# A change to a kernel

A Trainium2 kernel in raw Bass. Each change is traced through the code before it is run; then its result is given, and at the end why.

## The inputs

From the reference program:

~~~python
kernel_name = 'mk_gps_d1_gnn_r32_6f88d7'
~~~

The reference program's inputs, by name, type and shape:

~~~text
x: float32 [625, 256]
src: int32 [20625]
dst: int32 [20625]
edge_attr_64: float32 [20625, 64]
L0_gnn_Wn: float32 [3, 256, 256]
L0_gnn_bn: float32 [3, 256]
L0_gnn_We: float32 [3, 64, 256]
L0_gnn_be: float32 [3, 256]
L0_gnn_Wc: float32 [3, 512, 256]
L0_gnn_bc: float32 [3, 256]
L0_gnn_gamma: float32 [3, 256]
L0_gnn_beta: float32 [3, 256]
L0_mix_t: float32 [4]
L0_mix_w_qkv: float32 [256, 384]
L0_mix_mem_kv: float32 [2, 4, 32, 4]
L0_mix_w_out: float32 [128, 256]
L0_mix_b_out: float32 [256]
L0_mix_g_out: float32 [256]
L0_mix_g_pre: float32 [256]
L0_ffn_w1s: float32 [255, 256]
L0_ffn_b1s: float32 [255]
L0_ffn_w2s: float32 [255, 256, 256]
L0_ffn_b2s: float32 [255, 256]
~~~

## The kernel

This version passes the check below. Parts that the changes do not touch are left out, as marked.

~~~python
import numpy as np
import concourse.bass as bass
from concourse import mybir
from contextlib import ExitStack
F32 = mybir.dt.float32
BF16 = mybir.dt.bfloat16
F16 = mybir.dt.float16
I32 = mybir.dt.int32
ALU = mybir.AluOpType
ACT = mybir.ActivationFunctionType
AX = mybir.AxisListType
N = 625
D = 256
TP = 128
NT = 5
R = NT * TP
LAST = N - 4 * TP
DE = 64
EP = 125
EC = 5
NG = 20625 // (EP * EC)
RB = 8
ERB, ERG = 4, 3
WD = 25
NWD = 25
JW = WD * NT
E_AT, E_STEP = 3202, 191
NL = 3
H, DH, MEM = 4, 32, 4
HID = H * DH
LEVELS = 8
NODES = 2 ** LEVELS - 1
LEAVES = 2 ** (LEVELS - 1)
WIN = 128
NW = 5
RING = 32
PAIRS = RING // 2
NLHS = 3
EPS_LN = 1e-5
EPS_NORM = 1e-12
SORTED = range(1, LEVELS)
UNITS = [0] + [2 ** l + NW - 1 for l in SORTED]
BASE = [sum(UNITS[:l]) for l in range(LEVELS + 1)]
U = BASE[-1]
COLS = [slice(BASE[l], BASE[l + 1]) for l in range(LEVELS)]
HALF = ((0, 512), (512, R))
class Chain:
    def __init__(self, eng, sem):
        self.eng, self.sem, self.n = eng, sem, 0
    def __call__(self, ins):
        ins.then_inc(self.sem, 1)
        self.n += 1
    def wait(self):
        self.eng.wait_ge(self.sem, self.n)
def rows(i):
    return TP if i < NT - 1 else LAST
def graph_layer(nc, x, src, dst, edge, Wn, bn, We, be, Wc, bc, gamma, beta, w_qkv, mem_kv, w_out, b_out, g_out,
                g_pre, w1s, b1s, w2s, b2s, out):
    ctx = ExitStack()
    with ctx:
        def sem(name):
            return ctx.enter_context(nc.semaphore(name))
        def sb(name, shape, dt=F32):
            return ctx.enter_context(nc.sbuf_tensor(name, shape, dt))
        def part(region, at, p, *dims):
            n = int(np.prod(dims))
            names = "abcd"[:len(dims)]
            flat = region[0:p, at:at + n]
            if len(dims) == 1:
                return flat
            return flat.rearrange(f"p ({' '.join(names)}) -> p {' '.join(names)}", **dict(zip(names, dims)))
        def part16(region, at, p, dt, *dims):
            n = int(np.prod(dims))
            names = "abcd"[:len(dims)]
            flat = region[0:p, at:at + n // 2].bitcast(dt)
            if len(dims) == 1:
                return flat
            return flat.rearrange(f"p ({' '.join(names)}) -> p {' '.join(names)}", **dict(zip(names, dims)))
# ... lines 79 to 95 left out
        zeros_b = sb("zeros_b", [128, 512], BF16)
        below = sb("below", [128, 128], BF16)
        iota = sb("iota", [128, R], F16)
        row0 = sb("row0", [128, 1])
        kk = sb("kk", [128, U])
        mkv = sb("mkv", [HID, 2, MEM])
        mkvT = sb("mkvT", [MEM, 2, HID])
        thr = sb("thr", [NG, 28])
        lim = sb("lim", [NG, 2])
        cmp_i = sb("cmp_i", [NG, 2, 28])
        tw = sb("tw", [NG, 2, 2])
        tl = sb("tl", [NG, 5])
        over = sb("over", [NG, 4])
        tab_row = sb("tab_row", [1, 5, NG])
        tab_e = sb("tab_e", [1, 2, NG], I32)
        tab_any = sb("tab_any", [1, 1], I32)
        anyf = sb("anyf", [1, 1])
        idxT = sb("idxT", [EP, 3, EC, NG])
        stats = sb("stats", [128, NT, 6])
        mv = sb("mv", [128, NT, 2])
        rv = sb("rv", [128, 2, NT])
        rstd = sb("rstd", [128, NT])
        cnt = sb("cnt", [128, NT])
        rc = sb("rc", [128, NT])
        rch = sb("rch", [128, NT])
        cols = sb("cols", [128, NT, LEVELS])
        colp = sb("colp", [128, NT, LEVELS, 3], BF16)
        colr = sb("colr", [128, NT, LEVELS])
        rank_low = sb("rank_low", [128, NT])
        rank = sb("rank", [128, NT])
        rowid = sb("rowid", [128, NW])
        F4 = sb("F4", [128, LEVELS, NW - 1])
        nid = sb("nid", [128, U])
        lhs = sb("lhs", [128, NLHS, 2, WIN])
        reg_q = sb("reg_q", [128, 11740])
        reg_r = sb("reg_r", [128, 25768])
        reg_m = sb("reg_m", [128, 1218])
        bcr = part(reg_m, 0, 1, NL, D)
        vrow = part(reg_m, 768, 13, D)
        bd = part(reg_m, 1024, HID, HID)
        e65 = part(reg_m, 1152, 1, 66)
        er = part(reg_q, 0, EP, ERB * ERG, 2, EC * DE)
        qkv = part(reg_q, 7680, 128, NT, 3 * HID)
        qT = part(reg_q, 9600, HID, R)
        small = reg_q[:, 10240:11740]
        jhot = part16(reg_r, 0, EP, BF16, RB * EC, 2, 128)
        dhot = part16(reg_r, 5120, EP, BF16, RB * EC, 2 * TP)
        bhot = part16(reg_r, 10240, EP, BF16, RB * EC, 128)
        elo = part(reg_r, 12800, EP, RB, EC, 66)
        iota_w = part16(reg_r, 15440, 128, F16, NWD, 128)
        wn = part(reg_r, 17040, 128, 2, NL, D)
        wc = part(reg_r, 18576, 128, 4, NL, D)
        we = part(reg_r, 21648, DE, NL, D)
        wq = part(reg_r, 22416, 128, 2, 3 * HID)
        wo = part(reg_r, 23184, HID, D)
        w1 = part(reg_r, 23440, 128, 2, D)
        WnT = part(reg_r, 23952, 128, 2, 2, D)
        lhs_e = part(reg_r, 24976, 128, 2, NL, 66)
        lhs_n = part(reg_r, 25372, 128, 2, NL, 66)
        idxi = reg_r[0:NG, 5120:5120 + 2 * N].bitcast(I32).rearrange("p (j e) -> p j e", j=2)
        src_hi = reg_r[0:NG, 6370:6370 + N].bitcast(I32)
        idxf = part(reg_r, 6995, NG, 3, N)
        dst_f = part(reg_r, 8870, NG, N)
        wide_j = part16(reg_r, 0, EP, BF16, EC, NWD, 128)
        wide_d = part16(reg_r, 8000, EP, BF16, EC, R)
        wide_b = part16(reg_r, 9600, EP, BF16, EC, 128)
        key_all = part(reg_r, 9920, EP, 2, EC, NG)
        key_old = part(reg_r, 10250, EP, 2, EC, NG)
        bases = part(reg_r, 10580, EP, 2, NG)
        row_b = part(reg_r, 10646, 1, 2, NG)
        AT = part(reg_q, 0, 128, NT, R)
        sq = part(reg_q, 7680, 128, NT, D)
        z2 = part(reg_q, 3200, 128, NT, D)
        xhat = part(reg_q, 4480, 128, NT, D)
        y = part(reg_q, 5760, 128, NT, D)
        ET = part(reg_q, 7680, 66, R)
        rc_row = part(reg_q, 8320, 128, R)
        steps = part(reg_r, 17040, 128, NWD, 128)
        diag = part(reg_q, 8960, 128, NT, TP)
        E_sb = part(reg_q, 9600, 128, NT, 66)
        xf = part(reg_q, 10240, 128, NT, D)
        logit = part(reg_q, 0, 128, NT, 256)
        gw = part(reg_q, 1280, 128, NT, 256)
        path = part(reg_q, 3200, 128, NT, 256)
        root = part(reg_q, 4480, 128, NT, D)
        xp = part16(reg_r, 17040, 128, BF16, 3, NT, D)
        Pm = part16(reg_r, 18960, 128, BF16, NT, R)
        rb = part(reg_r, 20560, 128, NT, LEAVES)
        leafb = part16(reg_r, 21200, 128, BF16, NT, LEAVES)
        under = part16(reg_r, 21520, 128, BF16, NT, LEAVES)
        G4 = part(reg_r, 21840, 128, NW - 1, LEAVES)
        cmp = part(reg_r, 22352, 128, U, NW - 1)
        pos = part(reg_r, 23488, 128, NT, 256)
        xin_flat = xin[:, :, :].rearrange("p t d -> p (t d)")
        sel = xin_flat[0:3 * LEVELS, 0:512].bitcast(BF16).rearrange("p (q r) -> p q r", q=LEVELS)
        first = part(xin_flat, 512, 1, 2, U)
        W12_flat = W12[:, :, :, :].rearrange("p k l d -> p (k l d)")
        gwT = part(W12_flat, 0, 128, 2, R)
        xsT = part(W12_flat, 1280, 128, 2, R)
        leaf_rows = W12_flat[0:3 * LEVELS, 2560:2880].bitcast(BF16)
        win = part(reg_r, 24768, 128, U)
        pre = part(reg_r, 25050, 128, LEAVES)
        tab_pe = reg_m[0:1, 0:2 * U].bitcast(I32).rearrange("p (f u) -> p f u", f=2)
        tab_v = reg_m[0:1, 2 * U:3 * U].bitcast(I32)
        slotf = reg_m[0:1, 3 * U:4 * U].bitcast(I32)
        ring = part(reg_r, 0, 128, PAIRS, 2 * 2 * D)
        ring_flat = reg_r[:, 0:RING * 2 * D]
        xs = part(reg_q, 7680, 128, 2, 3 * R)
        nrow = reg_q[:, 0:3 * R].bitcast(I32)
        nleaf = reg_q[:, 3 * R:4 * R].bitcast(I32)
        PmT = part(reg_r, 17040, 128, NW, R)
        rank_row = part(reg_r, 20560, 128, R)
        rdiag = part(reg_r, 21200, 128, NT, TP)
        os_ = part(reg_q, 3200, 128, NW, D)
        fin = part(reg_q, 4480, 128, NT, D)
        ps = ctx.enter_context(nc.psum_tensor("ps", [128, 8, 512], F32))
        ps_flat = ps[:, :, :].rearrange("p b c -> p (b c)")
        in_idx, in_x, in_vec, in_we, in_bc, in_wq, in_mkv, in_wo, in_w1s, in_late = (
            sem(n) for n in ("in_idx", "in_x", "in_vec", "in_we", "in_bc", "in_wq", "in_mkv", "in_wo", "in_w1s",
                             "in_late"))
        in_w = [sem(f"in_w{l}") for l in range(NL)]
        in_er = [sem(f"in_er{b}") for b in range(ERB)]
        in_ring = [sem(f"in_ring{b}") for b in range(PAIRS)]
        s_out = sem("stored")
        v_chain, s_chain, g_chain = sem("v_chain"), sem("s_chain"), sem("g_chain")
        x_pad, made = sem("x_pad"), sem("made")
        MADE = {n: i + 1 for i, n in enumerate((
            "ident", "lhs", "e65", "ones", "thr", "iota", "iota_w", "below", "row0", "kk", "ones_b", "zeros_b", "bd",
            "lo_ones"))}
        idx_ready, p_idx, idx_T, tabs_e = sem("idx_ready"), sem("p_idx"), sem("idx_T"), sem("tabs_e")
        p_vec, lhs_cols, p_we, s_we = sem("p_vec"), sem("lhs_cols"), sem("p_we"), sem("s_we")
        p_wnT, s_wnT, p_raug, s_raug, p_w12, s_w12 = (sem(n) for n in (
            "p_wnT", "s_wnT", "p_raug", "s_raug", "p_w12", "s_w12"))
        var_r, s_rstd, xn_ready, p_xnT, s_hT, wq_ready = (sem(n) for n in (
            "var_r", "s_rstd", "xn_ready", "p_xnT", "s_hT", "wq_ready"))
        ss_ready, s_nrm, s16_ready, p_qkv, s_qkv = (sem(n) for n in ("ss_ready", "s_nrm", "s16_ready", "p_qkv", "s_qkv"))
        p_att, v_mkv, v_km, v_sub, s_exp = (sem(n) for n in ("p_att", "v_mkv", "v_km", "v_sub", "s_exp"))
        P_ATT = {n: i + 1 for i, n in enumerate(("mkv", "kT", "kmax", "context", "sums", "qT", "values"))}
# ... lines 234 to 250 left out
        p_sort, s_sort, p_rows, s_rows, p_spread, spread_read, xs_ready = (sem(n) for n in (
            "p_sort", "s_sort", "p_rows", "s_rows", "p_spread", "spread_read", "xs_ready"))
        lhs_full, used = sem("lhs_full"), sem("used")
        rdiag_ready, p_rr, s_rr, g_PmT, os_ready, p_fin, fin_ready = (sem(n) for n in (
            "rdiag_ready", "p_rr", "s_rr", "g_PmT", "os_ready", "p_fin", "fin_ready"))
        def high(ap):
            return ap.bitcast(BF16)[:, 1::2]
        def node_pair(n):
            return (n - 1) // 2
        def loads_of(p):
            return (in_ring[p % PAIRS], 16 * (p // PAIRS + 1))
        def er_loaded(g):
            b = g // ERG
            return (in_er[b % ERB], 32 * (b // ERB + 1))
        def registers(ap, engine, top):
            _, values = nc.values_load_multi_w_load_instructions(
                ap, engines=[engine], min_val=0, max_val=top,
                skip_runtime_bounds_check_because="tables of columns that are clamped where they are made")
            return values
        block = ctx.enter_context(nc.Block())
        def edge_block(e, b):
            g0, n = b * ERG, min(ERG, NG - b * ERG)
            s0 = (b % ERB) * ERG
            frm = edge[g0 * EC * EP:(g0 + n) * EC * EP, :].rearrange("(g p c) f -> p g (c f)", p=EP, c=EC)
            e.dma_start(er[0:112, s0:s0 + n, 0, :], frm[0:112]).then_inc(in_er[b % ERB], 16)
            e.dma_start(er[112:EP, s0:s0 + n, 0, :], frm[112:EP]).then_inc(in_er[b % ERB], 16)
        @block.sync
        def _(e):
# ... lines 279 to 301 left out
            e.wait_ge(tabs_e, 1)
            (again,) = registers(tab_any[0:1, 0:1], mybir.EngineType.SP, 1)
            e.wait_ge(edge_done, NG)
            with e.If(again > 0):
                with e.Fori(0, NG) as g:
                    e.wait_ge(w_done, g + 1)
                    frm = edge.rearrange("(g p c) f -> g p (c f)", p=EP, c=EC)
                    e.dma_start(er[0:112, 0:1, 0, :], frm[bass.ds(g, 1), 0:112, :].rearrange("g p f -> p g f")).then_inc(w_in, 16)
                    e.dma_start(er[112:EP, 0:1, 0, :], frm[bass.ds(g, 1), 112:EP, :].rearrange("g p f -> p g f")).then_inc(w_in, 16)
            def pair(p):
                e.dma_start(ring[:, p % PAIRS, :].rearrange("p (n c) -> p n c", n=2),
                            w2s[1 + 2 * p:3 + 2 * p].rearrange("n (p k) d -> p n (k d)", p=128)
                            ).then_inc(in_ring[p % PAIRS], 16)
            e.wait_ge(edges_end, 1)
            e.wait_ge(s_w1T, 1)
            for p in range((NODES - 1) // 2):
                if p >= PAIRS:
                    last = 2 * (p - PAIRS) + 2
                    l = (last + 1).bit_length() - 1
                    e.wait_ge(used, BASE[l] + last - (2 ** l - 1) + NW)
                pair(p)
            out_v = out[0:4 * TP, :].rearrange("(t p) d -> p t d", p=TP)
# ... lines 324 to 331 left out
        def _(e):
# ... lines 333 to 337 left out
            e.affine_select(out=ident[:, :], in_=ident[:, :], compare_op=ALU.not_equal, fill=1.0, base=0,
                            pattern=[[-1, 128]], channel_multiplier=1).then_inc(made, 1)
            c(e.memset(lhs_e, 0.0))
            e.memset(lhs_n, 0.0).then_inc(made, 1)
            c(e.memset(e65, 0.0))
            c.wait()
            e.memset(e65[:, 65:66], 1.0).then_inc(made, 1)
            e.memset(ones[:, :], 1.0).then_inc(made, 1)
            c(e.iota(thr[:, 0:24], [[WD, 24]], base=WD, channel_multiplier=0, allow_small_or_imprecise_dtypes=True))
            e.iota(thr[:, 24:28], [[TP, 4]], base=TP, channel_multiplier=0,
                   allow_small_or_imprecise_dtypes=True).then_inc(made, 1)
            e.iota(iota[:, :], [[1, R]], base=0, channel_multiplier=0,
                   allow_small_or_imprecise_dtypes=True).then_inc(made, 1)
            e.iota(iota_w, [[JW, NWD], [1, 128]], base=-1600, channel_multiplier=0,
                   allow_small_or_imprecise_dtypes=True).then_inc(made, 1)
            c(e.memset(below[:, :], 1.0))
            c.wait()
            e.affine_select(out=below[:, :], in_=below[:, :], compare_op=ALU.is_gt, fill=0.0, base=0,
                            pattern=[[1, 128]], channel_multiplier=-1).then_inc(made, 1)
            e.iota(row0[:, :], [[0, 1]], base=0, channel_multiplier=1,
                   allow_small_or_imprecise_dtypes=True).then_inc(made, 1)
            for l in SORTED:
                ins = e.iota(kk[:, COLS[l]], [[1, UNITS[l]]], base=0, channel_multiplier=0,
# ... lines 361 to 363 left out
                else:
                    ins.then_inc(made, 1)
            e.memset(ones_b[:, :], 1.0).then_inc(made, 1)
            e.memset(zeros_b[:, :], 0.0).then_inc(made, 1)
            c(e.memset(bd, 0.0))
            c.wait()
            for h in range(H):
# ... lines 371 to 374 left out
                else:
                    ins.then_inc(made, 1)
            e.wait_ge(made, MADE["bd"])
            c(e.memset(elo[:, :, :, 65:66], 0.0))
            e.memset(elo[:, :, :, 64:65], 1.0).then_inc(made, 1)
            def split(g):
                s = g % (ERB * ERG)
                e.wait_ge(*er_loaded(g))
                c(e.tensor_tensor(er[:, s, 1, :], er[:, s, 0, :], high(er[:, s, 0, :]), ALU.subtract))
                if g >= RB:
                    e.wait_ge(edge_done, g - RB + 1)
                c.wait()
                e.tensor_tensor(elo[:, g % RB, :, 0:DE], er[:, s, 1, :].rearrange("p (c f) -> p c f", c=EC),
                                high(er[:, s, 1, :]).rearrange("p (c f) -> p c f", c=EC),
                                ALU.subtract).then_inc(e_split, 1)
# ... lines 390 to 440 left out
            for w in range(NW):
                e.tensor_scalar(PmT[:, w, :], rank_row, rowid[:, w:w + 1], None, ALU.is_equal).then_inc(g_PmT, 1)
        @block.scalar
        def _(e):
# ... lines 445 to 448 left out
            e.dma_start(xin[112:LAST, NT - 1, :], x[4 * TP + 112:N, :]).then_inc(in_x, 16)
            e.dma_start(vrow[12:13, :], g_pre.unsqueeze(0)).then_inc(in_vec, 16)
            for r, v in enumerate((bn, be, gamma, beta)):
                e.dma_start(vrow[3 * r:3 * r + 3, :], v).then_inc(in_vec, 16)
            e.dma_start(wq, w_qkv.rearrange("(k p) d -> p k d", p=128)).then_inc(in_wq, 16)
            e.dma_start(mkv[:, :, :], mem_kv.rearrange("s h d m -> (h d) s m")).then_inc(in_mkv, 16)
            e.dma_start(bcr, bc.unsqueeze(0)).then_inc(in_bc, 16)
            def joint_hots(g):
                if g == 0:
                    e.wait_ge(idx_T, 1)
                    e.wait_ge(made, MADE["iota_w"])
                if g >= RB:
                    e.wait_ge(edge_done, g - RB + 1)
                for q in range(EC):
                    ins = e.activation(jhot[:, (g % RB) * EC + q, :, 0:JW + 1], iota_w[0:EP, 0:2, 0:JW + 1], ACT.Sign,
                                       scale=-1.0, bias=idxT[:, 1, q, g:g + 1])
                ins.then_inc(hot_j, 1)
            def combined(l):
                e.wait_ge(p_wnT, l + 1)
                e.copy(WnT[:, l % 2, :, :], ps[:, 6, :].rearrange("p (f k) -> p f k", f=2)).then_inc(s_wnT, 1)
                e.wait_ge(p_raug, l + 1)
                e.copy(rhs_aug[:, l, :], ps[0:66, 7, 0:D]).then_inc(s_raug, 1)
                for k in range(2):
                    e.wait_ge(p_w12, 2 * l + k + 1)
                    e.copy(W12[:, k, l, :], ps[:, 5, :]).then_inc(s_w12, 1)
            e.wait_ge(made, MADE["lhs"])
            e.wait_ge(p_we, 1)
            e.copy(lhs_e[:, :, :, 0:DE].rearrange("p f l c -> p l f c"),
# ... lines 477 to 532 left out
                def relu(i):
                    e.wait_ge(l_t, l * NT + i + 1)
                    for k in range(2):
                        ins = e.activation(hT[:, k, i * TP:(i + 1) * TP], ps[:, 5 + i % 3, k * TP:(k + 1) * TP], ACT.Relu,
                                           bias=vecT[:, k, 9 + l:10 + l], scale=vecT[:, k, 6 + l:7 + l])
                        if k == 0:
                            c(ins)
                        else:
                            ins.then_inc(l_hT, 1)
# ... lines 542 to 576 left out
            for i in range(NT):
                e.wait_ge(p_b2, min(i // 2 * 2 + 2, NT))
                e.copy(root[:, i, :], ps[:, 5 + i // 2, (i % 2) * D:(i % 2 + 1) * D]).then_inc(s_b2, 1)
            def sorted_tokens(m):
                k, (c0, c1) = m // 2, HALF[m % 2]
                e.wait_ge(p_sort, m + 1)
                e.copy(xsT[:, k, c0:c1], ps[:, (0, 1, 2, 7)[m], 0:c1 - c0]).then_inc(s_sort, 1)
# ... lines 584 to 593 left out
            e.wait_ge(used, U)
            e.copy(os_[:, 0:2, :], ps_flat[:, 0:2 * D].rearrange("p (w d) -> p w d", w=2)).then_inc(os_ready, 1)
        @block.vector
        def _(e):
# ... lines 598 to 606 left out
            c(e.scalar_tensor_tensor(out=idxf[:, 1, :], in0=dst_f, scalar=float(NT), in1=src_hi, op0=ALU.mult,
                                     op1=ALU.add))
            e.wait_ge(made, MADE["thr"])
            c.wait()
            for m in range(2):
# ... lines 612 to 649 left out
            c.wait()
            e.wait_ge(made, MADE["lhs"])
            c(e.tensor_tensor(lhs_e[:, :, :, DE:DE + 1].rearrange("p k l o -> p k (l o)"), vecT[:, :, 0:3], vecT[:, :, 3:6],
                              ALU.add))
# ... lines 654 to 656 left out
            for k in range(2):
                e.tensor_scalar(wq[:, k, :], wq[:, k, :], vecT[:, k, 12:13], None, ALU.mult).then_inc(wq_ready, 1)
            e.wait_ge(s_nrm, 1)
            c(e.tensor_scalar(small[:, 16:16 + NT], small[:, 16:16 + NT], EPS_NORM, float(1.0 / np.sqrt(D)), ALU.max,
# ... lines 661 to 671 left out
            def edge_hots(g):
                if g == 0:
                    e.wait_ge(idx_T, 1)
                    e.wait_ge(made, MADE["iota"])
                if g >= RB:
                    e.wait_ge(edge_done, g - RB + 1)
# ... lines 678 to 698 left out
            c.wait()
            e.tensor_scalar(small[:, 40:168], ident[:, :], km[:, 3:4], None, ALU.mult).then_inc(v_km, 1)
            qv = qkv[:, :, 0:HID].rearrange("p t (h d) -> p t h d", h=H)
            qs = small[:, 176:176 + NT * H]
# ... lines 703 to 722 left out
            edge_hots(4)
            e.wait_ge(made, MADE["bd"])
            e.wait_ge(p_att, P_ATT["sums"])
            e.tensor_tensor(small[:, 340:340 + HID], ps[:, 0, 0:HID], bd, ALU.mult).then_inc(v_ctx, 1)
# ... lines 727 to 729 left out
            e.wait_ge(v_ctx, 2)
            e.tensor_scalar(small[:, 480:480 + D], ps[:, 2, 0:D], small[:, 330:331], None, ALU.mult).then_inc(v_cw, 1)
            e.wait_ge(in_wo, 48)
            e.wait_ge(g_xx, 1)
# ... lines 734 to 789 left out
            c.wait()
            c(e.tensor_scalar(rch[:, :], rc[:, :], 0.5, None, ALU.mult))
            c.wait()
            e.tensor_tensor(diag, ident[:, :].unsqueeze(1).broadcast_to([128, NT, TP]),
                            rch[:, :].unsqueeze(2).broadcast_to([128, NT, TP]), ALU.mult).then_inc(rc_diag, 1)
            c(e.memset(E_sb[:, :, DE + 1:DE + 2], 1.0))
            e.tensor_tensor(E_sb[:, :, 0:DE + 1], E_sb[:, :, 0:DE + 1],
                            rc[:, :].unsqueeze(2).broadcast_to([128, NT, DE + 1]), ALU.mult).then_inc(E_ready, 1)
            c(e.memset(AT[:, :, N:R], 0.0))
            def count_window(q):
                n = min(4, NWD - 4 * q)
                of = steps[:, 4 * q:4 * q + n, :]
                if q < 6:
                    e.wait_ge(s_steps, q + 1)
                to = AT[:, :, 4 * q * WD:(4 * q + n) * WD].rearrange("p a (w d) -> p w d a", w=n)
                e.tensor_tensor(to, of[:, :, 0:JW].rearrange("p w (d a) -> p w d a", a=NT),
                                of[:, :, 1:JW + 1].rearrange("p w (d a) -> p w d a", a=NT),
                                ALU.subtract).then_inc(at_diff, 1)
            def scale_window(q):
                w = slice(4 * q * WD, min(4 * (q + 1) * WD, N))
                n = w.stop - w.start
                e.wait_ge(at_diff, q + 1)
                e.tensor_tensor(AT[:, :, w], AT[:, :, w], rc_row[:, w].unsqueeze(1).broadcast_to([128, NT, n]),
                                ALU.mult).then_inc(at_ready_v, 1)
            for q in range(7):
# ... lines 815 to 818 left out
            def layer_tile(l, i):
# ... lines 820 to 824 left out
                c.wait()
                c(e.tensor_scalar(rv[:, 0, i:i + 1], mv[:, i, 1:2], EPS_LN, None, ALU.add))
                c.wait()
                e.reciprocal(rv[:, 1, i:i + 1], rv[:, 0, i:i + 1]).then_inc(l_r, 1)
# ... lines 829 to 836 left out
            def tile_end(i):
                e.wait_ge(g_y, i + 1)
                e.scalar_tensor_tensor(out=acc[:, i, :], in0=y[:, i, :], scalar=0.0, in1=acc[:, i, :], op0=ALU.max,
                                       op1=ALU.add).then_inc(x1_ready, 1)
                e.wait_ge(x1_ready, i + 1)
                c(e.bn_stats(stats[:, i, :], acc[:, i, :]))
            def norm_end(i0, i1):
                c.wait()
                for i in range(i0, i1):
                    c(e.bn_aggr(mv[:, i, :], stats[:, i, :]))
                c.wait()
                c(e.tensor_scalar(rv[:, 0, i0:i1], mv[:, i0:i1, 1], EPS_LN, None, ALU.add))
                c.wait()
                e.reciprocal(rv[:, 1, i0:i1], rv[:, 0, i0:i1]).then_inc(l_r, 1)
                e.wait_ge(l_sq, NL * NT + (1 if i0 == 0 else 2))
                for i in range(i0, i1):
                    e.tensor_scalar(xf[:, i, :], acc[:, i, :], mv[:, i, 0:1], rstd[:, i:i + 1], ALU.subtract,
                                    ALU.mult).then_inc(xn_ready, 1)
# ... lines 855 to 865 left out
            e.wait_ge(lg_ready, NT)
            c(e.tensor_scalar(pos[:, :, 0:NODES], logit[:, :, 0:NODES], 0.0, None, ALU.is_gt))
            c(e.memset(path[:, :, 0:1], 1.0))
            for l in range(LEVELS - 1):
# ... lines 870 to 876 left out
                if l < LEVELS - 2:
                    c(ins)
                else:
                    ins.then_inc(path_ready, 1)
            leafm = path[:, :, LEAVES - 1:NODES]
            e.wait_ge(path_ready, 1)
            c(e.tensor_tensor(rb, leafm, iota[:, 0:LEAVES].unsqueeze(1).broadcast_to([128, NT, LEAVES]), ALU.mult))
            c.wait()
            c(e.tensor_reduce(out=cols[:, :, 0], in_=rb, axis=AX.X, op=ALU.add))
            c.wait()
            for i in range(NT):
                e.tensor_scalar(under[:, i, :], iota[:, 0:LEAVES], cols[:, i, 0:1], None,
                                ALU.is_gt).then_inc(under_ready, 1)
            e.wait_ge(p_pre, 1)
            e.tensor_copy(pre, ps[:, 2, 0:LEAVES]).then_inc(v_pre, 1)
            e.wait_ge(v_pre, 1)
            c(e.tensor_tensor(rb, leafm, pre.unsqueeze(1).broadcast_to([128, NT, LEAVES]), ALU.mult))
            c.wait()
            c(e.tensor_reduce(out=rank_low[:, :], in_=rb, axis=AX.X, op=ALU.add))
# ... lines 896 to 902 left out
            e.tensor_tensor(rank[:, :], rank[:, :], rank_low[:, :], ALU.add).then_inc(v_rank, 1)
            e.wait_ge(v_rank, 1)
            for i in range(NT):
                e.tensor_scalar(Pm[:, i, :], iota[:, :], rank[:, i:i + 1], None, ALU.is_equal).then_inc(v_Pm, 1)
            e.wait_ge(g_gw, 1)
            for l in SORTED:
                c(e.tensor_reduce(out=cols[:, :, l], in_=gw[:, :, 2 ** l - 1:2 ** (l + 1) - 1], axis=AX.X, op=ALU.add))
            c.wait()
            c(e.tensor_copy(colp[:, :, :, 0], cols[:, :, :]))
            c.wait()
            c(e.tensor_tensor(colr[:, :, :], cols[:, :, :], colp[:, :, :, 0], ALU.subtract))
            c.wait()
            c(e.tensor_copy(colp[:, :, :, 1], colr[:, :, :]))
            c.wait()
            e.tensor_tensor(colp[:, :, :, 2], colr[:, :, :], colp[:, :, :, 1], ALU.subtract).then_inc(colp_ready, 1)
            for w in range(1, NW):
                c(e.tensor_scalar(G4[:, w - 1, :], pre, float(w * WIN), None, ALU.is_le))
            c.wait()
            for l in SORTED:
                c(e.tensor_reduce(out=F4[:, l, :], in_=G4[:, :, LEAVES >> l::LEAVES >> l], axis=AX.X, op=ALU.add))
            c.wait()
            for w in range(1, NW):
                c(e.tensor_scalar(F4[:, 1:, w - 1], F4[:, 1:, w - 1], float(w), None, ALU.add))
            e.wait_ge(made, MADE["kk"])
            c.wait()
            for l in SORTED:
                c(e.tensor_tensor(cmp[:, COLS[l], :], kk[:, COLS[l]].unsqueeze(2).broadcast_to([128, UNITS[l], NW - 1]),
                                  F4[:, l, :].unsqueeze(1).broadcast_to([128, UNITS[l], NW - 1]), ALU.is_ge))
            c.wait()
            c(e.tensor_reduce(out=win, in_=cmp, axis=AX.X, op=ALU.add))
            c.wait()
            c(e.tensor_tensor(nid[:, :], kk[:, :], win, ALU.subtract))
            e.wait_ge(first_ready, 1)
            c(e.scalar_tensor_tensor(out=tab_v, in0=win[0:1, :], scalar=float(WIN), in1=first[:, 0, :], op0=ALU.mult,
                                     op1=ALU.add))
            c(e.tensor_scalar(tab_pe[:, 0, :], win[0:1, :], float(D), None, ALU.mult))
            c.wait()
            c(e.tensor_tensor(slotf, nid[0:1, :], first[:, 1, :], ALU.add))
            c.wait()
            e.tensor_scalar(tab_pe[:, 1, :], slotf, RING - 1, 9, ALU.bitwise_and,
                            ALU.logical_shift_left).then_inc(tabs_u, 1)
            e.wait_ge(p_spread, 1)
            e.wait_ge(s_gwT, NT)
            for n, (c0, c1) in enumerate(HALF):
                ins = e.tensor_copy(nleaf[:, c0:c1], ps[:, 3 + n, 0:c1 - c0])
                if n == 0:
                    c(ins)
                else:
                    ins.then_inc(spread_read, 1)
            e.wait_ge(spread_read, 1)
            e.wait_ge(s_sort, 4)
            e.wait_ge(tabs_u, 1)
            c.wait()
            def level_rows(l):
                b = l % 3
                c(e.tensor_scalar(nrow[:, b * R:(b + 1) * R], nleaf, LEVELS - 1 - l, None, ALU.logical_shift_right))
                e.wait_ge(p_spread, l + 1)
                for n, (c0, c1) in enumerate(HALF):
                    ins = e.tensor_tensor(xs[:, :, b * R + c0:b * R + c1], xsT[:, :, c0:c1],
                                          ps[:, (3, 5)[l % 2] + n, 0:c1 - c0].unsqueeze(1).broadcast_to([128, 2, c1 - c0]),
                                          ALU.mult)
                    if n == 0:
                        c(ins)
                    else:
                        ins.then_inc(spread_read, 1)
            level_rows(1)
            for l in SORTED:
                e.wait_ge(spread_read, l + 1)
                c.wait()
                for k in range(UNITS[l]):
                    u = BASE[l] + k
                    if u % 6 == 0:
                        offs = registers(tab_v[0:1, u:min(u + 6, U)], mybir.EngineType.DVE, 2 * R + 4 * WIN)
                    if u >= NLHS:
                        e.wait_ge(used, u - NLHS + 1)
                    e.scalar_tensor_tensor(out=lhs[:, u % NLHS, :, :],
                                           in0=nrow[:, bass.ds(offs[u % 6], WIN)].unsqueeze(1).broadcast_to([128, 2, WIN]),
                                           scalar=nid[:, u:u + 1], in1=xs[:, :, bass.ds(offs[u % 6], WIN)],
                                           op0=ALU.is_equal, op1=ALU.mult).then_inc(lhs_full, 1)
                    if k == 2 and l < LEVELS - 1:
                        level_rows(l + 1)
                    if k == 8 and l == LEVELS - 1:
                        e.tensor_tensor(rdiag, ident[:, :].unsqueeze(1).broadcast_to([128, NT, TP]),
                                        rank[:, :].unsqueeze(2).broadcast_to([128, NT, TP]), ALU.mult
                                        ).then_inc(rdiag_ready, 1)
            e.wait_ge(used, U)
            e.tensor_copy(os_[:, 2:, :], ps_flat[:, 2 * D:NW * D].rearrange("p (w d) -> p w d", w=NW - 2)
                          ).then_inc(os_ready, 1)
            e.wait_ge(g_acc, 2)
            for i in range(NT):
                e.wait_ge(p_fin, i + 1)
                e.tensor_tensor(fin[:, i, :], ps[:, 3 + i, 0:D], acc[:, i, :], ALU.add).then_inc(fin_ready, 1)
        @block.tensor
        def _(e):
            def mm(to, lhsT, rhs, start, stop):
                return e.matmul(to, lhsT, rhs, start=start, stop=stop, skip_group_check=True)
            def tr(to, frm, k):
                return e.transpose(to, frm, ident[0:k, 0:k])
            e.wait_ge(made, MADE["ident"])
            e.wait_ge(in_we, 16)
            for l in range(NL):
                for f in range(2):
                    ins = tr(ps[:, 7, (l * 2 + f) * DE:(l * 2 + f + 1) * DE], we[:, l, f * 128:(f + 1) * 128], DE)
            ins.then_inc(p_we, 1)
            e.wait_ge(in_vec, 80)
            for k in range(2):
                ins = tr(ps[:, 6, k * 13:(k + 1) * 13], vrow[:, k * 128:(k + 1) * 128], 13)
            ins.then_inc(p_vec, 1)
            e.wait_ge(idx_ready, 1)
            for j in range(3):
                for q in range(EC):
# ... lines 1014 to 1025 left out
            def combine(l):
                e.wait_ge(in_w[l], 32)
                if l == 0:
                    e.wait_ge(lhs_cols, 1)
                    e.wait_ge(s_we, 1)
                    e.wait_ge(in_bc, 16)
                    e.wait_ge(made, MADE["e65"])
                else:
                    e.wait_ge(s_wnT, l)
                    e.wait_ge(s_raug, l)
# ... lines 1036 to 1068 left out
            for i in range(NT):
                e.wait_ge(s_qkv, i + 1)
                to = ps[:, 2, i * TP:(i + 1) * TP] if i < 4 else ps[:, 3, 0:LAST]
                ins = tr(to, qkv[0:rows(i), i, HID:2 * HID], rows(i))
            ins.then_inc(p_att, 1)
            combine(1)
            e.wait_ge(v_km, 1)
            e.wait_ge(made, MADE["ones"])
            mm(ps[:, 4, 0:HID], ones[:, :], small[:, 40:168], True, True).then_inc(p_att, 1)
            e.wait_ge(s_exp, 3)
# ... lines 1079 to 1087 left out
            for i in range(NT):
                to = ps[:, 3, i * TP:(i + 1) * TP] if i < 4 else ps[:, 4, 0:TP]
                ins = tr(to, qkv[:, i, 0:HID], 128)
            ins.then_inc(p_att, 1)
# ... lines 1092 to 1103 left out
            for i in range(NT):
                if i >= 2:
                    e.wait_ge(v_mo, i - 1)
                mm(ps[:, i % 2, 0:D], qT[:, i * TP:(i + 1) * TP], small[:, 480:480 + D], True, True).then_inc(p_mo, 1)
            e.wait_ge(made, MADE["zeros_b"])
            e.wait_ge(s_w12, 2 * NL)
            e.wait_ge(s_raug, NL)
            e.wait_ge(s_w1T, 1)
            e.wait_ge(v_mo, NT)
            e.wait_ge(made, MADE["lo_ones"])
            for b in range(8):
                mm(ps[:, b, :], zeros_b[:, 0:128], zeros_b[:, :], True, True)
            for g in range(NG):
                if g % 3 == 0:
                    at_ws = registers(tab_e[0:1, 0, g:g + 3], mybir.EngineType.PE, (NWD - 2) * 128)
                    at_es = registers(tab_e[0:1, 1, g:g + 3], mybir.EngineType.PE, E_AT + (NT - 2) * E_STEP)
                at_w, at_e = at_ws[g % 3], at_es[g % 3]
                s, se = g % RB, g % (ERB * ERG)
                e.wait_ge(hot_d, g + 1)
                e.wait_ge(e_split, g + 1)
                for q in range(EC):
                    f = slice(q * DE, (q + 1) * DE)
                    for t in range(2):
                        lhsT = dhot[:, s * EC + q, t * TP:(t + 1) * TP]
                        two = ps_flat[:, bass.ds(at_e + t * E_STEP, 130)].rearrange("p (j c) -> p j c", j=2)
                        mm(two[:, :, 0:DE], lhsT, er[:, se, :, f].bitcast(BF16)[:, :, 1::2], False, False)
                        mm(ps_flat[:, bass.ds(at_e + t * E_STEP, DE + 1)], lhsT, high(elo[:, s, q, 0:DE + 1]), False, False)
                e.wait_ge(hot_b, g + 1)
                e.wait_ge(hot_j, g + 1)
# ... lines 1133 to 1160 left out
            def h_w2(l, tiles):
                for i in tiles:
                    if l == 0:
                        e.wait_ge(s_steps, i + 1)
                    else:
                        e.wait_ge(l_hT, (l - 1) * NT + i + 1)
                    for k in range(2):
                        ins = mm(ps[:, i, 0:D], hT[:, k, i * TP:(i + 1) * TP], W12[:, k, l, D:2 * D], k == 0, k == 1)
                    ins.then_inc(l_z2, 1)
# ... lines 1170 to 1175 left out
            for i in range(NT):
                to = ps[0:66, 7, i * TP:(i + 1) * TP] if i < 4 else ps[0:66, 6, 384:384 + TP]
                ins = tr(to, E_sb[:, i, :], 128)
            ins.then_inc(p_ET, 1)
            for l in range(NL):
                def back(i):
                    e.wait_ge(l_xh, l * NT + i + 1)
                    if i >= 3:
                        e.wait_ge(l_hT, l * NT + i - 2)
                    for k in range(2):
                        ins = tr(ps[:, 5 + i % 3, k * TP:(k + 1) * TP], xhat[:, i, k * 128:(k + 1) * 128], 128)
                    ins.then_inc(l_t, 1)
# ... lines 1188 to 1227 left out
            ins.then_inc(p_root, 1)
            e.wait_ge(made, MADE["ones_b"])
            e.wait_ge(s_leafb, 1)
            for i in range(NT):
                to = ps[:, 3, i * LEAVES:(i + 1) * LEAVES] if i < 4 else ps[:, 4, 0:LEAVES]
                for j in range(i):
                    mm(to, ones_b[:, :], leafb[:, j, :], j == 0, False)
# ... lines 1235 to 1252 left out
            def sort_tokens(m):
                k, (c0, c1) = m // 2, HALF[m % 2]
                for q in range(3):
                    for i in range(NT):
                        ins = mm(ps[:, (0, 1, 2, 7)[m], 0:c1 - c0], xp[:, q, i, k::2], Pm[:, i, c0:c1],
                                 q == 0 and i == 0, q == 2 and i == NT - 1)
                ins.then_inc(p_sort, 1)
            e.wait_ge(v_Pm, NT)
            e.wait_ge(x_rest, 2)
            e.wait_ge(s_gwT, NT)
            sort_tokens(0)
            sort_tokens(1)
            e.wait_ge(colp_ready, 1)
            e.wait_ge(s_b2, NT)
            for n, (c0, c1) in enumerate(HALF):
                for i in range(NT):
                    ins = mm(ps[0:3 * LEVELS, 5 + n, 0:c1 - c0], colp[:, i, :, :].rearrange("p q r -> p (q r)"),
                             Pm[:, i, c0:c1], i == 0, i == NT - 1)
            ins.then_inc(p_rows, 1)
            e.wait_ge(v_pre, 1)
            sort_tokens(2)
            sort_tokens(3)
            def spread(l):
                if l >= 2:
                    e.wait_ge(spread_read, l - 1)
                for n, (c0, c1) in enumerate(HALF):
                    ins = mm(ps[:, (3, 5)[l % 2] + n, 0:c1 - c0], sel[:, l, :], leaf_rows[:, c0:c1], True, True)
                ins.then_inc(p_spread, 1)
            e.wait_ge(s_rows, 1)
            e.wait_ge(sel_ready, 1)
            e.wait_ge(v_rank, 1)
            spread(0)
            spread(1)
            e.wait_ge(s_sort, 4)
            for b in range(3):
                mm(ps[:, b, :], zeros_b[:, 0:128], zeros_b[:, :], True, True)
            e.wait_ge(tabs_u, 1)
            seen = -1
            for l in SORTED:
                for k in range(UNITS[l]):
                    u = BASE[l] + k
                    if u % 6 == 0:
                        at_ws = registers(tab_pe[0:1, 0, u:min(u + 6, U)], mybir.EngineType.PE, (NW - 1) * D)
                        at_ns = registers(tab_pe[0:1, 1, u:min(u + 6, U)], mybir.EngineType.PE, (RING - 1) * 2 * D)
                    if k == 1 and l < LEVELS - 1:
                        spread(l + 1)
                    p = node_pair(2 ** l - 1 + min(k, 2 ** l - 1))
                    if p > seen:
                        e.wait_ge(*loads_of(p))
                        seen = p
                    e.wait_ge(lhs_full, u + 1)
                    at_w, at_n = at_ws[u % 6], at_ns[u % 6]
                    for h in range(2):
                        ins = mm(ps_flat[:, bass.ds(at_w, D)], lhs[:, u % NLHS, h, :],
                                 ring_flat[:, bass.ds(at_n + h * D, D)], False, False)
                    ins.then_inc(used, 1)
                    if k == 10 and l == LEVELS - 1:
                        e.wait_ge(rdiag_ready, 1)
                        mm(ps[:, 5, :], ones[:, :], rdiag[:, 0:4, :].rearrange("p t n -> p (t n)"), True, True)
                        mm(ps[:, 6, 0:TP], ones[:, :], rdiag[:, 4, :], True, True).then_inc(p_rr, 1)
            e.wait_ge(s_rr, 2)
            e.wait_ge(g_PmT, NW)
            e.wait_ge(os_ready, 2)
            for i in range(NT):
                for w in range(NW):
                    ins = mm(ps[:, 3 + i, 0:D], PmT[:, w, i * TP:(i + 1) * TP], os_[:, w, :], w == 0, w == NW - 1)
                ins.then_inc(p_fin, 1)
_INS = ["x", "src", "dst", "edge_attr_64", "L0_gnn_Wn", "L0_gnn_bn", "L0_gnn_We", "L0_gnn_be", "L0_gnn_Wc", "L0_gnn_bc",
        "L0_gnn_gamma", "L0_gnn_beta", "L0_mix_w_qkv", "L0_mix_mem_kv", "L0_mix_w_out", "L0_mix_b_out",
        "L0_mix_g_out", "L0_mix_g_pre", "L0_ffn_w1s", "L0_ffn_b1s", "L0_ffn_w2s", "L0_ffn_b2s"]
def kernel(**inputs):
    import numpy as _np
    import concourse.bacc as _bacc
    from concourse import mybir as _mybir
    from concourse.bass_utils import run_bass_kernel_spmd as _run
    nc = _bacc.Bacc("TRN2", target_bir_lowering=False, num_devices=1)
    arrays, args = {}, []
    for name in _INS:
        a = _np.ascontiguousarray(inputs[name])
        arrays[f"in_{name}_dram"] = a
        args.append(nc.dram_tensor(f"in_{name}_dram", a.shape, _mybir.dt.from_np(a.dtype), kind="ExternalInput").ap())
    out = nc.dram_tensor("out_0_dram", (N, D), F32, kind="ExternalOutput").ap()
    graph_layer(nc, *args, out)
    r = _run(nc, [arrays], core_ids=[0])
    return r.results[0]["out_0_dram"]
~~~

## The check

Each version is built for the chip and then run in the instruction-level simulator with its race detector on. The run must end, and the outputs must be finite and agree with the reference within bounds. A version can fail by a data race, a semaphore race, a deadlock, NaN or inf, wrong values, a read of memory that it has not written, or a refusal by the build. The simulator fills memory that was never written with NaN and refuses most reads of bytes that still belong to an earlier tile.

## Change 1, to the kernel above

~~~diff
--- before.py
+++ after.py
@@ -35,7 +35,8 @@
 NW = 5
 RING = 32
 PAIRS = RING // 2
-NLHS = 3
+NLHS = 7
+RU = 12
 EPS_LN = 1e-5
 EPS_NORM = 1e-12
 SORTED = range(1, LEVELS)
@@ -126,7 +127,8 @@
         rowid = sb("rowid", [128, NW])
         F4 = sb("F4", [128, LEVELS, NW - 1])
         nid = sb("nid", [128, U])
-        lhs = sb("lhs", [128, NLHS, 2, WIN])
+        tab_pe = sb("tab_pe", [1, U, 2], I32)
+        tab_v = sb("tab_v", [1, U], I32)
         reg_q = sb("reg_q", [128, 11740])
         reg_r = sb("reg_r", [128, 25768])
         reg_m = sb("reg_m", [128, 1218])
@@ -195,8 +197,7 @@
         leaf_rows = W12_flat[0:3 * LEVELS, 2560:2880].bitcast(BF16)
         win = part(reg_r, 24768, 128, U)
         pre = part(reg_r, 25050, 128, LEAVES)
-        tab_pe = reg_m[0:1, 0:2 * U].bitcast(I32).rearrange("p (f u) -> p f u", f=2)
-        tab_v = reg_m[0:1, 2 * U:3 * U].bitcast(I32)
+        lhs = part(reg_q, 5760, 128, NLHS, 2, WIN)
         slotf = reg_m[0:1, 3 * U:4 * U].bitcast(I32)
         ring = part(reg_r, 0, 128, PAIRS, 2 * 2 * D)
         ring_flat = reg_r[:, 0:RING * 2 * D]
@@ -933,13 +934,13 @@
             c.wait()
             c(e.tensor_tensor(nid[:, :], kk[:, :], win, ALU.subtract))
             e.wait_ge(first_ready, 1)
-            c(e.scalar_tensor_tensor(out=tab_v, in0=win[0:1, :], scalar=float(WIN), in1=first[:, 0, :], op0=ALU.mult,
+            c(e.scalar_tensor_tensor(out=tab_v[:, :], in0=win[0:1, :], scalar=float(WIN), in1=first[:, 0, :], op0=ALU.mult,
                                      op1=ALU.add))
-            c(e.tensor_scalar(tab_pe[:, 0, :], win[0:1, :], float(D), None, ALU.mult))
+            c(e.tensor_scalar(tab_pe[:, :, 0], win[0:1, :], float(D), None, ALU.mult))
             c.wait()
             c(e.tensor_tensor(slotf, nid[0:1, :], first[:, 1, :], ALU.add))
             c.wait()
-            e.tensor_scalar(tab_pe[:, 1, :], slotf, RING - 1, 9, ALU.bitwise_and,
+            e.tensor_scalar(tab_pe[:, :, 1], slotf, RING - 1, 9, ALU.bitwise_and,
                             ALU.logical_shift_left).then_inc(tabs_u, 1)
             e.wait_ge(p_spread, 1)
             e.wait_ge(s_gwT, NT)
@@ -955,6 +956,8 @@
             c.wait()
             def level_rows(l):
                 b = l % 3
+                if l > 3:
+                    e.wait_ge(lhs_full, BASE[l - 2])
                 c(e.tensor_scalar(nrow[:, b * R:(b + 1) * R], nleaf, LEVELS - 1 - l, None, ALU.logical_shift_right))
                 e.wait_ge(p_spread, l + 1)
                 for n, (c0, c1) in enumerate(HALF):
@@ -971,8 +974,8 @@
                 c.wait()
                 for k in range(UNITS[l]):
                     u = BASE[l] + k
-                    if u % 6 == 0:
-                        offs = registers(tab_v[0:1, u:min(u + 6, U)], mybir.EngineType.DVE, 2 * R + 4 * WIN)
+                    if u % RU == 0:
+                        offs = registers(tab_v[0:1, u:min(u + RU, U)], mybir.EngineType.DVE, 2 * R + 4 * WIN)
                     if u >= NLHS:
                         e.wait_ge(used, u - NLHS + 1)
                     e.scalar_tensor_tensor(out=lhs[:, u % NLHS, :, :],
@@ -1291,9 +1294,9 @@
             for l in SORTED:
                 for k in range(UNITS[l]):
                     u = BASE[l] + k
-                    if u % 6 == 0:
-                        at_ws = registers(tab_pe[0:1, 0, u:min(u + 6, U)], mybir.EngineType.PE, (NW - 1) * D)
-                        at_ns = registers(tab_pe[0:1, 1, u:min(u + 6, U)], mybir.EngineType.PE, (RING - 1) * 2 * D)
+                    if u % RU == 0:
+                        at = registers(tab_pe[0:1, u:min(u + RU, U), :].rearrange("p u f -> p (u f)"),
+                                       mybir.EngineType.PE, (RING - 1) * 2 * D)
                     if k == 1 and l < LEVELS - 1:
                         spread(l + 1)
                     p = node_pair(2 ** l - 1 + min(k, 2 ** l - 1))
@@ -1301,7 +1304,9 @@
                         e.wait_ge(*loads_of(p))
                         seen = p
                     e.wait_ge(lhs_full, u + 1)
-                    at_w, at_n = at_ws[u % 6], at_ns[u % 6]
+                    at_w = nc.s_assert_within(at[2 * (u % RU)], 0, (NW - 1) * D,
+                                              skip_runtime_bounds_check_because="windows are clamped where they are made")
+                    at_n = at[2 * (u % RU) + 1]
                     for h in range(2):
                         ins = mm(ps_flat[:, bass.ds(at_w, D)], lhs[:, u % NLHS, h, :],
                                  ring_flat[:, bass.ds(at_n + h * D, D)], False, False)
~~~

### Trace

**Step 1. The hunks, in order.**
- a. `NLHS` goes from 3 to 7; `RU = 12` is new.
- b. The own tensor `lhs` is dropped; `tab_pe` [1, U, 2] and `tab_v` [1, U] become own I32 tensors.
- c. `lhs` becomes a view of `reg_q` from word 5760; the `reg_m` views of the tables go.
- d. The VectorE table writes use the new shapes; two outputs now have step 2.
- e. `level_rows` gains `e.wait_ge(lhs_full, BASE[l - 2])` for l > 3.
- f. VectorE loads `offs` 12 at a time.
- g. PE loads 24 interleaved values in one `registers` call, bound 15872.
- h. `at_w` is narrowed by `nc.s_assert_within`; `at_n` is the odd entry.

**Step 2. Constants.** UNITS = [0, 6, 8, 12, 20, 36, 68, 132]. BASE = [0, 0, 6, 14, 26, 46, 82, 150, 282]. U = 282, which fits `win` at 24768 ending at 25050, where `pre` starts.

**Step 3. Space.** The old `lhs` took 3·2·128·4 = 3072 bytes a partition. The new tables take 2256 + 1128 = 3384 bytes. Growth is 312 bytes. The full total cannot be formed, since lines 79 to 95 are left out; the three regions alone are (11740 + 25768 + 1218)·4 = 154,904 bytes.

**Step 4. Extent of `lhs`.** It holds 7·2·128 = 1792 words, so 5760 to 7552. Slot s starts at 5760 + 256·s; slot 6 is 7296 to 7552. Does it overlap a buffer live in the unit loop?
- `xs`: 7680 to 7680 + 2·1920 = 11520. Clear.
- `nrow` 0 to 1920, `nleaf` 1920 to 2560. Clear.
- `os_` 3200 to 4480; `fin` and `root` 4480 to 5760. They end exactly where `lhs` begins.
- `y`: 5760 to 7040, overlapping slots 0 to 4.
- `er`: 0 to 12·640 = 7680, overlapping all slots.

Two earlier tenants remain to be traced.

**Step 5. Is `y` finished before the first `lhs` write?** The printed reader is `tile_end`: `in0=y[:, i, :]`, with `.then_inc(x1_ready, 1)` followed by `e.wait_ge(x1_ready, i + 1)` on VectorE itself. That read has completed before any later VectorE instruction, the `lhs` write included. The write of `y` is covered by `e.wait_ge(g_y, i + 1)` in the same function. Other uses of `y` lie in left-out lines (390 to 440 and 542 to 576). The first `lhs` write also sits behind `lg_ready`, `p_pre`, `p_spread` and `s_sort` 4, a chain that descends from the last layer's `xn_ready`. On the printed lines nothing touches `y` after it.

**Step 6. Is `er` finished?** Its printed readers are GpSimd `split` and the PE edge matmuls. The PE later issues `sort_tokens`, whose `p_sort` feeds ScalarE's `s_sort`, and VectorE has `e.wait_ge(s_sort, 4)` before the loop. The Trainium skill, "TensorE: Matmul & The Clock Gate", states that matmuls start and end in program order, so the edge matmuls are done by then. The PE waited on `e_split` for every g, and `split` has `c.wait()` between its write of `er` and that increment. Slots 5 and 6, beyond `y`, have no later printed tenant.

**Step 7. The `lhs` ring.** The writer has `if u >= NLHS: e.wait_ge(used, u - NLHS + 1)`.
- u = 0 to 6: slots 0 to 6, no wait.
- u = 7: slot 0, `used` ≥ 1, unit 0's second matmul done.
- u = 150: slot 3, `used` ≥ 144, covering unit 143, slot 3.
- u = 281: slot 1, `used` ≥ 275, covering unit 274, slot 1.

The reader has `e.wait_ge(lhs_full, u + 1)`, and each write fills its whole slot. Both semaphores have a single incrementing engine.

**Step 8. Reuse of `nrow` and `xs` buffers.** `level_rows(l)` overwrites buffer l % 3, last read by level l − 3, whose last unit is BASE[l − 2] − 1. The new wait asks for exactly that count.
- l = 4: called at u = 16; needs `lhs_full` ≥ 6; 17 increments are issued.
- l = 5: u = 28, needs 14.
- l = 7: u = 84, needs 46.

VectorE has already issued these increments, and each depends only on earlier PE units. The write-after-read is ordered and the wait can be met.

**Step 9. Does the longer lead lose an ordering?** VectorE may now be 7 units ahead, not 3. In `level_rows(l + 1)` it reads banks 3/4 or 5/6 after `e.wait_ge(p_spread, l + 2)`. The PE rewrites them only after `e.wait_ge(spread_read, l - 1)` in `spread(l)`; for `spread(3)` that is count 2, the increment of `level_rows(1)`, the last reader of banks 5/6. None of this goes through `used`. `rdiag` at 21200 to 21840 covers `leafb` and `under`; at u = 158 VectorE has `used` ≥ 152, after the PE's reads of them. The `p_rr` matmuls into banks 5/6 at u = 160 follow `lhs_full` ≥ 161, and level 7 began with `e.wait_ge(spread_read, l + 1)`, count 8, after the last read of those banks. The PE's own waits are unchanged.

**Step 10. Deadlock?** At k = 2 of level l, VectorE needs `spread(l + 1)`, which the PE issues at k = 1 after unit BASE[l]; that `lhs` is already written. Its wait `spread_read` ≥ l was met when VectorE entered level l. A looser `used` wait adds no cycle.

**Step 11. Tables.** `tab_pe[:, :, 0]` and `[:, :, 1]` are [1, 282] views with step 2 on partition 0. Both are written in full; `c.wait()` stands between column 0's write and the instruction that raises `tabs_u`, and it covers `tab_v` too. Both readers hold `e.wait_ge(tabs_u, 1)`. Flattened `(u f)`, entry 2j is the window offset and 2j + 1 the ring offset, as `at[2 * (u % RU)]` and `at[2 * (u % RU) + 1]` expect. Last batch: u = 276, six units, 12 values; u = 281 uses indices 10 and 11. `slotf` stays at words 846 to 1128 of `reg_m`.

**Step 12. Bounds.** `at_w` ≤ 4·256 = 1024, plus 256 is inside 4096 columns once narrowed; `win` counts four comparisons, so it is at most 4. `at_n` ≤ 31·512 = 15872, plus 512 is 16384, the size of `ring_flat`.

**Step 13. Registers.** Live values rise from 12 to 24 on the PE, now from one call, and from 6 to 12 on VectorE, beside any derived address values. How many registers an engine has, and how many values one load call accepts, the Trainium skill does not say. The printed lines give no limit either, so this stays an open risk and not a finding.

**Step 14. Weighing.** No race, unwritten read, bad index or cycle appears in the printed lines. The possible faults, in the order they would be met: space if the unseen total is tight, then a build refusal over the 24-value load or `s_assert_within`, then an unseen late use of `y`. None is shown. The riskiest new access is the first `lhs` write over `y`, whose read in `tile_end` is closed by `e.wait_ge(x1_ready, i + 1)`. The forecast is a pass.

Verdict before the run: it passes the check (chance of passing: 70 in 100).

### Result

The version failed with a data race.

~~~text
RaceCondition: Single-core race (core 0)
WRITE(reg_q) without proper synchronization with prior op READ(reg_q) which is DVE instruction #631, but this WRITE is only synchronized with DVE instructions through #630.
Prior Instruction I-2236 : DVE TensorScalarPtr wait:S[used]>=4 out=[dt.float32@reg_q_set+6528:[[11740, 128], [1, 256]]] in=[dt.int32@reg_q_set:R[DVE_tmp_2203][[11740, 128], [0, 2], [1, 128]], dt.float32@nid_set+10:[[282, 128], [1, 1]], dt.float32@reg_q_set:R[DVE_tmp_2209][[11740, 128], [1920, 2], [1, 128]]] op0=AluOpType.is_equal reverse0=False op1=AluOpType.mult reverse1=False apply_transpose=False is_tensor_scalar_addr=False is_scalar_tensor_tensor=True is_tensor_tensor_scan=False negate_second_output=False  update:S[lhs_full]++1
Current Instruction I-2327 : DVE TensorScalarPtr wait:S[lhs_full]>=6 out=[dt.int32@reg_q_set+640:[[11740, 128], [1, 640]]] in=[dt.int32@reg_q_set+1920:[[11740, 128], [1, 640]], 3] op0=AluOpType.logical_shift_right reverse0=False op1=AluOpType.bypass reverse1=False apply_transpose=False is_tensor_scalar_addr=False is_scalar_tensor_tensor=False is_tensor_tensor_scan=False negate_second_output=False  update:S[v_chain]++1
~~~

## Trying a fix

The write is `level_rows(4)` filling `nrow` words 640 to 1279. The read is unit 10 (`nid_set+10`, slot 3 at 6528), in level 2. `level_rows(4)` follows unit 16, whose wait was `used` >= 14 with three slots and is 10 with `NLHS = 7`. That covers units 0 to 9, which fits #630; #631 is unit 10. Step 8 counted only level 1 (`lhs_full` >= 6), and step 9 missed the order that `used` had carried. Level 2 likely reads words 1280 to 1919, but `first` is made in left-out lines and the message prints no register value, so the overlap charged is not visible. A repair must order the issued reads before the refill. `lhs_full` does so without shortening the ring, and one line in `level_rows` serves every level.

~~~diff
--- before.py
+++ after.py
@@ -957,6 +957,6 @@
             def level_rows(l):
                 b = l % 3
-                if l > 3:
-                    e.wait_ge(lhs_full, BASE[l - 2])
+                if l > 1:
+                    e.wait_ge(lhs_full, BASE[l - 1] + 3)
                 c(e.tensor_scalar(nrow[:, b * R:(b + 1) * R], nleaf, LEVELS - 1 - l, None, ALU.logical_shift_right))
                 e.wait_ge(p_spread, l + 1)
~~~

`level_rows(l)` runs after unit BASE[l - 1] + 2, so count BASE[l - 1] + 3 is already issued and can be met: 17 for l = 4, 85 for l = 7. Every earlier dynamic read is then ordered before the `nrow` and `xs` writes, whatever its register held. No memory is added and the seven slots stay. The remaining risk is a later conflict in `reg_q`, or one in left-out lines, that this failure hid; a pass is more likely than not. Chance of passing: 76 in 100.

The patched version gave wrong values.

~~~text
output 0 (625, 256): relative error 2.040e-01 (under 2e-2 is asked for); farthest at (4, 250): -0.6828303337097168 for -13.81663990020752
~~~

### A second try, on top of the first

The first cause was wrong, and its patch only ordered a read that had the wrong address. Change 1 loads `offs` for `RU = 12` units, at u = 0, 12, 24 and so on, but the `lhs` write still picks `offs[u % 6]`, in `in0` and in `in1`. For u % 12 from 6 to 11 it takes the offset of the unit six before. Unit 10 takes `offs[4]`, which belongs to unit 4 of level 1. So it likely read buffer 1, the words 640 to 1279 that `level_rows(4)` refills: that is the race reported. With the wait widened, the wrong `nrow` and `xs` columns show as wrong values. Both indices need `u % RU`. The PE's indices already have it. The wait on `BASE[l - 2]` was right and is restored.

~~~diff
--- before.py
+++ after.py
@@ -957,6 +957,6 @@
             def level_rows(l):
                 b = l % 3
-                if l > 1:
-                    e.wait_ge(lhs_full, BASE[l - 1] + 3)
+                if l > 3:
+                    e.wait_ge(lhs_full, BASE[l - 2])
                 c(e.tensor_scalar(nrow[:, b * R:(b + 1) * R], nleaf, LEVELS - 1 - l, None, ALU.logical_shift_right))
                 e.wait_ge(p_spread, l + 1)
@@ -980,6 +980,6 @@
                         e.wait_ge(used, u - NLHS + 1)
                     e.scalar_tensor_tensor(out=lhs[:, u % NLHS, :, :],
-                                           in0=nrow[:, bass.ds(offs[u % 6], WIN)].unsqueeze(1).broadcast_to([128, 2, WIN]),
-                                           scalar=nid[:, u:u + 1], in1=xs[:, :, bass.ds(offs[u % 6], WIN)],
+                                           in0=nrow[:, bass.ds(offs[u % RU], WIN)].unsqueeze(1).broadcast_to([128, 2, WIN]),
+                                           scalar=nid[:, u:u + 1], in1=xs[:, :, bass.ds(offs[u % RU], WIN)],
                                            op0=ALU.is_equal, op1=ALU.mult).then_inc(lhs_full, 1)
                     if k == 2 and l < LEVELS - 1:
~~~

Each unit now reads with its own offset: unit 10 with `offs[10]`, unit 281 with `offs[5]` of the six loaded at u = 276. Units of level l then stay in buffer l % 3, so `lhs_full` >= BASE[l - 2] covers every reader of the buffer that `level_rows(l)` refills. All 12 loaded values are now live on VectorE, which may raise the register need. The build and the last run show no other fault, so a pass is likely. Chance of passing: 91 in 100.

The patched version passed the check.

The run confirms that indexing `offs[u % RU]` removes both the race and the wrong values, with `BASE[l - 2]` restored; it was not run on a chip. This cures the fault and keeps seven slots and the batches of twelve. The first try guessed at `first` and said "the overlap charged is not visible"; the printed `offs[u % 6]` showed the wrong entry. Its "Level 2 likely reads words 1280 to 1919" was false for unit 10. Its charge that "step 9 missed the order that `used` had carried" was also wrong: with each unit's own offset, the restored `lhs_full` wait gives the order that the refill needs. That each level's own offsets stay in buffer l % 3 still rests on `first`, which left-out lines make; the reported pair and the pass fit it.

## Why change 1 failed

A batch of loaded values must be indexed by the batch size that loaded it. Before the change, batches of six made `u % 6` name each unit's own entry. The check adds that a VectorE write needs a wait or an explicit drain behind an earlier VectorE read of the same bytes. The Trainium skill, "VectorE: DVE Perf Modes", measures same-engine read-after-write, so harm from this race is unsettled; by the code, wrong windows give wrong `lhs` on a chip too.

The trace in hindsight. Step 1f noted "VectorE loads `offs` 12 at a time", and no step visited the readers of `offs`. Step 11 checked the PE's `at[2 * (u % RU)]` but not the unchanged `bass.ds(offs[u % 6], WIN)`, printed in the kernel four and five lines below the load. Running u = 6 to 11 by hand shows indices 0 to 5 into a batch that starts at unit 0.

Step 8 rested on this gap. Its count for the last reader of buffer l % 3 holds where each unit uses its own offset, so "The write-after-read is ordered" does not stand for the failing version. The first try made the same assumption: it widened a wait whose count was sound, and wrong values came out. Step 14's "No race, unwritten read, bad index or cycle" falls too, and its "riskiest new access" points away from the fault. Step 13's rise "from 6 to 12 on VectorE" was false for the failing version, which loads twelve values there but uses only indices 0 to 5. The open risk of step 13 did not occur: the version was built and reached the simulator, and the patched version passed with twelve offsets on VectorE.

To carry over. When the batch size of a register load changes, find every index into the loaded values, lines outside the diff included, and run a trip past the old batch size. Then recheck any wait whose count assumes which buffer those offsets reach. When a race pairs a read with the refill of a buffer that its level should not reach, check the index before widening the wait.
